# A change to a kernel

A Trainium2 kernel in Tile for eight cores. Each change is traced through the code before it is run; then its result is given, and at the end why.

## The reference

~~~python
import numpy as np
import jax
import jax.numpy as jnp
def _softmax(x, axis=-1):
    return jax.nn.softmax(x, axis=axis)
def _gelu(x):
    return jax.nn.gelu(x, approximate=True)
def _silu(x):
    return jax.nn.silu(x)
def _sigmoid(x):
    return jax.nn.sigmoid(x)
def _layernorm(x, axis=-1, eps=1e-05):
    m = jnp.mean(x, axis=axis, keepdims=True)
    v = jnp.var(x, axis=axis, keepdims=True)
    return (x - m) / jnp.sqrt(v + eps)
def _scatter_add(tgt, idx, src, axis=0):
    return tgt.at[idx].add(src)
def _segment_sum(src, seg, n):
    return jax.ops.segment_sum(src, seg, n)
kernel_name = 'mk_seq_preln_d1_jaxref_r8_d914cf'
def setup_float32(seed: int=0):
    np.random.seed(seed)
    _w = jnp.asarray
    def _L0_attn_setup():
        import jax, jax.numpy as jnp
        import numpy as np
        N_HEADS = 16
        HEAD_DIM = 64
        DIM = 128
        BATCH = 2
        SEQ = 256
        key = jax.random.key(0)
        ks = jax.random.split(key, 6)
        hd = N_HEADS * HEAD_DIM
        scale_in = 1.0 / np.sqrt(DIM)
        scale_out = 1.0 / np.sqrt(hd)
        return {'x': jax.random.normal(ks[0], (BATCH, SEQ, DIM), dtype=jnp.float32), 'Wq': jax.random.normal(ks[1], (DIM, hd), dtype=jnp.float32) * scale_in, 'Wk': jax.random.normal(ks[2], (DIM, hd), dtype=jnp.float32) * scale_in, 'Wv': jax.random.normal(ks[3], (DIM, hd), dtype=jnp.float32) * scale_in, 'Wo': jax.random.normal(ks[4], (hd, DIM), dtype=jnp.float32) * scale_out, 'bo': jnp.zeros((DIM,), dtype=jnp.float32)}
    _L0_attn_in = _L0_attn_setup()
    def _L0_ffn_setup():
        import jax, jax.numpy as jnp
        import numpy as np
        NUM_EXPERTS = 160
        TOP_K = 8
        ROUTED_SCALE = 2.5
        HIDDEN = 128
        INTER = 64
        key = jax.random.key(0)
        ks = jax.random.split(key, 7)
        B, S = (1, 256)
        return {'hidden_states': jax.random.normal(ks[0], (B, S, HIDDEN), dtype=jnp.float32), 'router_w': jax.random.normal(ks[1], (NUM_EXPERTS, HIDDEN), dtype=jnp.float32) * 0.02, 'expert_bias': jnp.zeros((NUM_EXPERTS,), dtype=jnp.float32), 'w_gate': jax.random.normal(ks[2], (NUM_EXPERTS, INTER, HIDDEN), dtype=jnp.float32) * 0.02, 'w_down': jax.random.normal(ks[3], (NUM_EXPERTS, HIDDEN, INTER), dtype=jnp.float32) * 0.02, 'w_gate_shared': jax.random.normal(ks[4], (INTER, HIDDEN), dtype=jnp.float32) * 0.02, 'w_down_shared': jax.random.normal(ks[5], (HIDDEN, INTER), dtype=jnp.float32) * 0.02}
    _L0_ffn_in = _L0_ffn_setup()
    _d = {'L0_attn_x': _L0_attn_in['x'], 'L0_attn_Wq': _L0_attn_in['Wq'], 'L0_attn_Wk': _L0_attn_in['Wk'], 'L0_attn_Wv': _L0_attn_in['Wv'], 'L0_attn_Wo': _L0_attn_in['Wo'], 'L0_attn_bo': _L0_attn_in['bo'], 'L0_ffn_router_w': _L0_ffn_in['router_w'], 'L0_ffn_expert_bias': _L0_ffn_in['expert_bias'], 'L0_ffn_w_gate': _L0_ffn_in['w_gate'], 'L0_ffn_w_down': _L0_ffn_in['w_down'], 'L0_ffn_w_gate_shared': _L0_ffn_in['w_gate_shared'], 'L0_ffn_w_down_shared': _L0_ffn_in['w_down_shared']}
    _x0 = _d['L0_attn_x']
    _d['L0_attn_x'] = jax.random.normal(jax.random.fold_in(jax.random.key(0), 1), (16, 256, 128), dtype=_x0.dtype)
    del _x0
    return _d
def reference_float32(L0_attn_x, L0_attn_Wq, L0_attn_Wk, L0_attn_Wv, L0_attn_Wo, L0_attn_bo, L0_ffn_router_w, L0_ffn_expert_bias, L0_ffn_w_gate, L0_ffn_w_down, L0_ffn_w_gate_shared, L0_ffn_w_down_shared):
    def _L0_attn_ref(x, Wq, Wk, Wv, Wo, bo):
        import jax, jax.numpy as jnp
        import numpy as np
        N_HEADS = 16
        HEAD_DIM = 64
        DIM = 128
        BATCH = 2
        SEQ = 256
        b, s, _ = x.shape
        q = (x @ Wq).reshape(b, s, N_HEADS, HEAD_DIM)
        k = (x @ Wk).reshape(b, s, N_HEADS, HEAD_DIM)
        v = (x @ Wv).reshape(b, s, N_HEADS, HEAD_DIM)
        dot = jnp.einsum('bihd,bkhd->bhik', q, k)
        w = jax.nn.softmax(dot / jnp.sqrt(jnp.float32(HEAD_DIM)), axis=-1)
        a = jnp.einsum('bhij,bjhd->bihd', w, v)
        a = a.reshape(b, s, N_HEADS * HEAD_DIM)
        return a @ Wo + bo
    def _L0_ffn_ref(hidden_states, router_w, expert_bias, w_gate, w_down, w_gate_shared, w_down_shared):
        import jax, jax.numpy as jnp
        import numpy as np
        NUM_EXPERTS = 160
        TOP_K = 8
        ROUTED_SCALE = 2.5
        HIDDEN = 128
        INTER = 64
        B, S, H = hidden_states.shape
        x = hidden_states.reshape(-1, H)
        T = x.shape[0]
        logits = x @ router_w.T + expert_bias[None, :]
        probs = jax.nn.sigmoid(logits)
        top_w, top_idx = jax.lax.top_k(probs, TOP_K)
        top_w = top_w / (jnp.sum(top_w, axis=-1, keepdims=True) + 1e-09)
        top_w = top_w * ROUTED_SCALE
        combine = jnp.zeros((T, NUM_EXPERTS), dtype=x.dtype)
        combine = combine.at[jnp.arange(T)[:, None], top_idx].set(top_w)
        h1 = jax.nn.silu(jnp.einsum('th,eih->eti', x, w_gate))
        h1w = h1 * combine.T[:, :, None]
        routed = jnp.einsum('eti,ehi->th', h1w, w_down)
        shared = jax.nn.silu(x @ w_gate_shared.T) @ w_down_shared.T
        return (routed + shared).reshape(B, S, H)
    x = L0_attn_x
    x = x + _L0_attn_ref(_layernorm(x, axis=-1), L0_attn_Wq, L0_attn_Wk, L0_attn_Wv, L0_attn_Wo, L0_attn_bo)
    x = x + _L0_ffn_ref(_layernorm(x, axis=-1), L0_ffn_router_w, L0_ffn_expert_bias, L0_ffn_w_gate, L0_ffn_w_down, L0_ffn_w_gate_shared, L0_ffn_w_down_shared)
    return x
_drawn_inputs = setup_float32
def setup_float32(seed=0):
    import zlib
    import numpy as np
    out = dict(_drawn_inputs(seed))
    spreads = {'L0_attn_bo': (0.0, 0.1), 'L0_ffn_expert_bias': (0.0, 0.578)}
    factors = {'L0_ffn_router_w': 3.685,
     'L0_ffn_w_gate': 3.522,
     'L0_ffn_w_down': 3.508,
     'L0_ffn_w_gate_shared': 3.117,
     'L0_ffn_w_down_shared': 3.07}
    for name, (base, spread) in spreads.items():
        noise = np.random.default_rng([zlib.crc32(name.encode()), seed]).standard_normal(out[name].shape)
        drawn = base * np.exp(spread * noise) if base else spread * noise
        out[name] = jnp.asarray(drawn.astype(out[name].dtype))
    for name, factor in factors.items():
        out[name] = (out[name] * factor).astype(out[name].dtype)
    return out
def setup_inputs():
    return {k: jnp.asarray(v).astype(jnp.bfloat16) for k, v in setup_float32(0).items()}
def reference(**inputs):
    out = reference_float32(**{k: v.astype(jnp.float32) for k, v in inputs.items()})
    return jax.tree.map(lambda v: v.astype(jnp.bfloat16), out)
~~~

## The kernel

This version passes the check below. Lines that stand in the diff are not repeated here, as marked.

~~~python
# ... lines 1 to 3 stand in the diff
BF = mybir.dt.bfloat16
F32 = mybir.dt.float32
# ... lines 6 to 11 stand in the diff
        "L0_attn_x": (MESH, None, None),
        "L0_ffn_w_gate": (MESH, None, None),
        "L0_ffn_w_down": (MESH, None, None),
    }
def kernel(tc, ins, outs):
    nc = tc.nc
    x_in = ins["L0_attn_x"]
    out = outs[0]
    NT, NB, H, D, E, NP = 4, 2, 16, 64, 160, 8
    groups = [list(range(8))]
    from contextlib import ExitStack
    ctx = ExitStack()
    with ctx:
# ... lines 25 to 51 stand in the diff
        rw_b = const.tile([32, 128], BF, name="rw_b")
        nc.sync.dma_start(out=rw_a[:], in_=ins["L0_ffn_router_w"][0:128, :])
        nc.sync.dma_start(out=rw_b[:], in_=ins["L0_ffn_router_w"][128:160, :])
        wo = const.tile([128, 8, 128], BF, name="wo")
        nc.sync.dma_start(out=wo[:], in_=ins["L0_attn_Wo"][:, :].rearrange("(k p) d -> p k d", p=128))
        wgs = const.tile([64, 128], BF, name="wgs")
        wds = const.tile([128, 64], BF, name="wds")
        nc.sync.dma_start(out=wgs[:], in_=ins["L0_ffn_w_gate_shared"][:, :])
        nc.sync.dma_start(out=wds[:], in_=ins["L0_ffn_w_down_shared"][:, :])
        eb_b = const.tile([128, E], BF, name="eb_b")
        nc.sync.dma_start(out=eb_b[:], in_=ins["L0_ffn_expert_bias"][:].partition_broadcast(128))
# ... lines 63 to 90 stand in the diff
                    scalar2=rs[:, i : i + 1],
# ... lines 92 to 300 stand in the diff
~~~

## The check

Each version is built for the chip and then run in the instruction-level simulator with its race detector on. The run must end, and the outputs must be finite and agree with the reference within bounds. A version can fail by a data race, a semaphore race, a deadlock, NaN or inf, wrong values, a read of memory that it has not written, or a refusal by the build. The simulator fills memory that was never written with NaN and refuses most reads of bytes that still belong to an earlier tile. Tile gives a tile its slot at its first write; tiles of one tag take their slots in the order in which the code first writes them, while other ready work may be reordered; a deadlock over slots is found when the kernel is built.

## Change 1, to the kernel above

~~~diff
--- before.py
+++ after.py
@@ -1,3 +1,4 @@
+import re
 import concourse.bass as bass
 from concourse import mybir
 from concourse.masks import make_identity
@@ -6,6 +7,23 @@
 ACTF = mybir.ActivationFunctionType
 ALU = mybir.AluOpType
 AX = mybir.AxisListType
+ORDER = """
+xT0 xTc0 xT1 q02 xTc1 k00 q02e k03 k10 k00e k03e q01 k10e k01 q01e q03 k01e q00 q03e k02 A1 k02e q00e v10 A3 E1 v10e v01 k13 wg1 v01e E3 q11
+A7 k13e wg0 wg1e q11e A4 v00 E7 wg0e wd1 wd0 v00e E4 k12 A2 wd0e B1 E2 wd1e A6 B4 N1 q12 E6 N4 A0 q13 q12e v31 E0 A5 k12e v11 q13e v31e B0
+v11e A14 N0 v20 E5 v30 v20e B3 B2 v30e N3 B6 A15 E14 N2 sw N6 T0 E15 swc A11 B7 T0e E11 B5 k11 N7 O0 k11e v21 A10 X0 v21e A13 N5 q10 E10 B11
+La0 T1 N11 E13 B14 A9 q10e B10 E9 Lb0 A12 T1e R0 E12 Rc0 A8 N14 L0 O1 Lg0 E8 N10 B9 G0 Ka0 Th0 B12 Pb0 N9 G1 U0 Kb0 B8 X1 B13 N12 C0 La1 S10
+N13 Ss0 gt0 G2 U1 C0e S20 B15 N8 U2 G3 N15 T2 U3 Lb1 gs0 G4 T2e R1 T3 U4 Rc1 G5 Sx0 T3e L1 S11 G6 U5 Lg1 O3 Ka1 U6 O2 M0 G7 X3 Ss1 X2 Th1 M1
+G8 Pb1 U7 S21 La2 D0 Sx1 D1 U8 M2 G9 La3 gt1 D2 U9 Kb1 gs1 G10 M3 C1 U10 G11 Lb3 C1e D3 U11 M4 G12 Lb2 R3 D4 M5 U12 G13 Rc3 M6 L3 R2 G14 U13
+Rc2 M7 L2 D5 U14 Lg2 D6 Lg3 M8 D7 Th2 Th3 Ka2 D8 Pb3 Pb2 M9 S13 gt2 G15 Ss3 gs2 G16 U15 M10 D9 Ka3 S12 U16 S23 D10 Sx3 G17 M11 Ss2 gt3 G18
+Kb3 U17 M12 S22 C3 gs3 U18 D11 C3e G19 M13 G20 U19 F0 D12 M14 D13 U20 Sx2 M15 G21 D14 Kb2 U21 M16 C2 M17 D15 C2e G22 D16 M18 U22 G23 M19 D17
+U23 G24 D18 U24 G25 D19 U25 G26 F1 M20 U26 G27 D20 M21 U27 G28 M22 D21 U28 G29 M23 D22 U29 M24 G30 D23 M25 U30 G31 M26 D24 U31 G32 M27 D25
+U32 G33 M28 D26 U33 G34 M29 D27 U34 G35 M30 D28 U35 D29 M31 G36 F2 M32 G37 U36 D30 D31 U37 M33 D32 M34 D33 M35 G38 G39 M36 U38 D34 D35 U39
+M37 D36 M38 D37 M39 D38 D39 F3
+"""
+ENG = dict(p.split(":") for p in """
+q00e:D k00e:A q01e:D k01e:A q02e:A k02e:A q03e:D k03e:D v00e:D v01e:D v10e:D v11e:A q10e:D k10e:A q11e:D k11e:D q12e:D k12e:D q13e:A k13e:D
+v20e:D v21e:A v30e:A v31e:D wg0e:D wd0e:D wg1e:A wd1e:D T0e:D C0e:D T1e:D C1e:D T2e:D C2e:D T3e:D C3e:D
+""".split())
 MESH = ("core_a", "core_b", "hbm")
 def input_shard_spec():
     return {
@@ -25,27 +43,25 @@
         const = ctx.enter_context(tc.tile_pool(name="const", bufs=1))
         work = ctx.enter_context(tc.tile_pool(name="work", bufs=2))
         pexp = ctx.enter_context(tc.tile_pool(name="pexp", bufs=5))
-        cbp = ctx.enter_context(tc.tile_pool(name="cbp", bufs=11))
-        moe = ctx.enter_context(tc.tile_pool(name="moe", bufs=4))
+        cbp = ctx.enter_context(tc.tile_pool(name="cbp", bufs=12))
+        moe = ctx.enter_context(tc.tile_pool(name="moe", bufs=3))
         dram = ctx.enter_context(tc.tile_pool(name="dram", bufs=1, space=bass.MemoryType.DRAM))
-        ps2 = ctx.enter_context(tc.tile_pool(name="ps2", bufs=3, space=bass.MemoryType.PSUM))
-        ps1 = ctx.enter_context(tc.tile_pool(name="ps1", bufs=2, space=bass.MemoryType.PSUM))
+        ps2 = ctx.enter_context(tc.tile_pool(name="ps2", bufs=2, space=bass.MemoryType.PSUM))
+        ps1 = ctx.enter_context(tc.tile_pool(name="ps1", bufs=4, space=bass.MemoryType.PSUM))
         x_sb = const.tile([128, NT, 128], BF, name="x_sb")
         nc.sync.dma_start(
             out=x_sb[:].rearrange("p (b t) d -> p b (t d)", b=2), in_=x_in[:, :, :].rearrange("b (p t) d -> p b (t d)", t=2)
         )
-        wg_n = const.tile([128, 10, 128], BF, name="wg_n")
-        nc.scalar.dma_start(
-            out=wg_n[:], in_=ins["L0_ffn_w_gate"][:, :, :].rearrange("(k a) i h -> (a i) k h", a=2)
-        )
-        wd_n = const.tile([128, 20, 64], BF, name="wd_n")
-        nc.sync.dma_start(out=wd_n[:], in_=ins["L0_ffn_w_down"][:, :, :].rearrange("e h i -> h e i"))
         wq = const.tile([128, 1024], BF, name="wq")
         wk = const.tile([128, 1024], BF, name="wk")
         wv = const.tile([128, 1024], BF, name="wv")
         nc.scalar.dma_start(out=wq[:], in_=ins["L0_attn_Wq"][:, :])
         nc.sync.dma_start(out=wk[:], in_=ins["L0_attn_Wk"][:, :])
         nc.scalar.dma_start(out=wv[:], in_=ins["L0_attn_Wv"][:, :])
+        wg_n = const.tile([128, 10, 128], BF, name="wg_n")
+        nc.sync.dma_start(out=wg_n[:], in_=ins["L0_ffn_w_gate"][:, :, :].rearrange("e i h -> (e i) h").rearrange("(p f) h -> p f h", f=10))
+        wd_n = const.tile([128, 20, 64], BF, name="wd_n")
+        nc.sync.dma_start(out=wd_n[:], in_=ins["L0_ffn_w_down"][:, :, :].rearrange("e h i -> h e i"))
         bo_b = const.tile([128, 128], BF, name="bo_b")
         nc.sync.dma_start(out=bo_b[:], in_=ins["L0_attn_bo"][:].partition_broadcast(128))
         rw_a = const.tile([128, 128], BF, name="rw_a")
@@ -63,28 +79,42 @@
         ident = const.tile([128, 128], BF, name="ident")
         make_identity(nc, ident[:])
         mhalf = const.tile([128, NT], F32, name="mhalf")
-        nc.vector.memset(mhalf[:], -0.5)
         warm = const.tile([128, 512], BF, name="warm")
-        nc.vector.memset(warm[:], 0.0)
-        va = const.tile([128, NT, H, 65], BF, name="va")
+        va = [[const.tile([128, 8, 65], BF, name=f"va{t}{h}") for h in range(2)] for t in range(NT)]
         wgsT = const.tile([128, 128], BF, name="wgsT")
         wdsT = const.tile([128, 128], BF, name="wdsT")
-        pwarm = ps2.tile([128, 2, 512], F32, name="pwarm", tag="two")
-        for i in range(10):
-            nc.tensor.matmul(pwarm[:, 0, :], lhsT=warm[:, 0:128], rhs=warm[:], start=True, stop=True)
-        def layernorm(src, dst, n):
-            st = work.tile([128, n, 6], F32, name="ln_st")
-            mv = work.tile([128, n, 2], F32, name="ln_mv")
+        xn = const.tile([128, NT, 128], BF, name="xn")
+        xnT = [const.tile([128, 256], BF, name=f"xnT{b}") for b in range(NB)]
+        wmine = [const.tile([128, 10, 128], BF, name=f"wmine{h}") for h in range(2)]
+        wallg = const.tile([128, 8, 1280], BF, name="wallg")
+        walld = const.tile([128, 8, 1280], BF, name="walld")
+        qT = [[const.tile([128, 2, 256], BF, name=f"qT{b}{h}") for h in range(4)] for b in range(NB)]
+        kT = [[const.tile([128, 2, 256], BF, name=f"kT{b}{h}") for h in range(4)] for b in range(NB)]
+        xb = [const.tile([128, 128], F32, name=f"xb{g}") for g in range(NT)]
+        rwT = const.tile([128, E], BF, name="rwT")
+        x1 = [const.tile([128, 128], F32, name=f"x1{g}") for g in range(NT)]
+        gs = [const.tile([128, 1], F32, name=f"gs{g}") for g in range(NT)]
+        x2T = [const.tile([128, 128], BF, name=f"x2T{g}") for g in range(NT)]
+        rcs = const.tile([128, NT, H], F32, name="rcs")
+        ob = [const.tile([128, 2, 128], BF, name=f"ob{b}") for b in range(NB)]
+        oall = [const.tile([128, 8, 256], BF, name=f"oall{b}") for b in range(NB)]
+        cbq = []
+        st = {}
+        def ln_stats(src, n):
+            stt = work.tile([128, n, 6], F32, name="ln_st", tag="ln_st")
+            mv = work.tile([128, n, 2], F32, name="ln_mv", tag="ln_mv")
             for i in range(n):
-                nc.vector.bn_stats(out=st[:, i, :], in_=src[:, i, :])
+                nc.vector.bn_stats(out=stt[:, i, :], in_=src[:, i, :])
             for i in range(n):
-                nc.vector.bn_aggr(out=mv[:, i, :], in_=st[:, i, :])
-            rs = work.tile([128, n], F32, name="ln_rs")
-            ve = work.tile([128, n], F32, name="ln_ve")
+                nc.vector.bn_aggr(out=mv[:, i, :], in_=stt[:, i, :])
+            ve = work.tile([128, n], F32, name="ln_ve", tag="ln_ve")
             nc.vector.tensor_scalar_add(ve[:], mv[:, :, 1], 1e-5)
+            rs = work.tile([128, n], F32, name="ln_rs", tag="ln_rs")
             nc.gpsimd.tensor_tensor(out=rs[:], in0=ve[:], in1=mhalf[:, 0:n], op=ALU.pow)
+            return mv, rs
+        def ln_apply(src, dst, n, mv, rs, eng=nc.vector):
             for i in range(n):
-                nc.vector.tensor_scalar(
+                eng.tensor_scalar(
                     out=dst[:, i, :],
                     in0=src[:, i, :],
                     scalar1=mv[:, i, 0:1],
@@ -92,209 +122,287 @@
                     op0=ALU.subtract,
                     op1=ALU.mult,
                 )
-        xn = const.tile([128, NT, 128], BF, name="xn")
-        layernorm(x_sb, xn, NT)
-        xnT = const.tile([128, 512], BF, name="xnT")
-        pt = ps1.tile([128, 512], BF, name="pt", tag="one")
-        for i in range(NT):
-            nc.tensor.transpose(pt[:, i * 128 : (i + 1) * 128], xn[:, i, :], ident[:])
-        nc.vector.tensor_copy(xnT[:], pt[:])
-        wmine = const.tile([128, 2, 10, 128], BF, name="wmine")
-        wflat = wmine[:].rearrange("p s k f -> p (s k) f")
-        for k0, k1 in ((0, 8), (8, 10), (10, 18), (18, 20)):
-            pw = ps1.tile([128, 8, 128], BF, name="pw", tag="one")
-            for k in range(k0, k1):
-                src = wg_n[:, k, :] if k < 10 else wd_n[:, 2 * (k - 10) : 2 * (k - 10) + 2, :].rearrange("p a i -> p (a i)")
-                nc.tensor.transpose(pw[:, k - k0, :], src, ident[:])
-            nc.scalar.copy(wflat[:, k0:k1, :], pw[:, 0 : k1 - k0, :])
-        wall = const.tile([128, 8, 2 * 10 * 128], BF, name="wall")
-        mine2 = wmine[:].rearrange("p s k f -> p (s k f)")
-        with tc.collective(replica_groups=groups, shared_outs=[wall[:]], sems=1) as cc:
-            (recv,) = cc.sems
-            inc = cc.remote_dma_broadcast_einops(wall[:], mine2, remote_sem=recv, repeat="R p f -> S p R f")
-            cc.wait_inc(recv, inc, acquire=[wall[:]])
-        def wgT(t):
-            r, k = divmod(t, 10)
-            return wall[:, r, k * 128 : (k + 1) * 128]
-        def wdT(t):
-            r, k = divmod(t, 10)
-            return wall[:, r, 1280 + k * 128 : 1280 + (k + 1) * 128]
-        qT = const.tile([128, NP, 512], BF, name="qT")
-        kT = const.tile([128, NP, 512], BF, name="kT")
-        for g in range(4):
-            for w, dst, eng in ((wq, qT, "a"), (wk, kT, "v")):
-                ps = ps2.tile([128, 2, 512], F32, name="qk", tag="two")
-                for j in range(2):
-                    p = 2 * g + j
-                    nc.tensor.matmul(ps[:, j, :], lhsT=w[:, p * 128 : (p + 1) * 128], rhs=xnT[:], start=True, stop=True)
-                if eng == "a":
-                    nc.scalar.copy(dst[:, 2 * g : 2 * g + 2, :], ps[:])
-                else:
-                    nc.vector.tensor_copy(dst[:, 2 * g : 2 * g + 2, :], ps[:])
-        nc.vector.memset(va[:, :, :, 64:65], 1.0)
-        for t in range(NT):
-            ps = ps2.tile([128, 2, 512], F32, name="vv", tag="two")
+        def evac(n, dst, src):
+            if ENG[n] == "A":
+                nc.scalar.copy(dst, src)
+            else:
+                nc.vector.tensor_copy(dst, src)
+        def xT(b):
+            pt = st["xT", b] = ps1.tile([128, 256], BF, name="pt", tag="one")
+            for i in range(2):
+                nc.tensor.transpose(pt[:, i * 128 : (i + 1) * 128], xn[:, 2 * b + i, :], ident[:])
+        def xTc(b):
+            nc.vector.tensor_copy(xnT[b][:], st.pop(("xT", b))[:])
+        def q(b, u, w=wq, key="q"):
+            ps = st[key, b, u] = ps1.tile([128, 2, 256], F32, name="qk", tag="one")
             for j in range(2):
-                nc.tensor.matmul(
-                    ps[:, j, :], lhsT=xnT[:, t * 128 : (t + 1) * 128], rhs=wv[:, j * 512 : (j + 1) * 512], start=True, stop=True
-                )
-            if t % 2 == 0:
-                nc.scalar.copy(va[:, t, :, 0:64], ps[:].rearrange("p a (h d) -> p (a h) d", d=64))
-            else:
-                nc.vector.tensor_copy(va[:, t, :, 0:64], ps[:].rearrange("p a (h d) -> p (a h) d", d=64))
-        xb = const.tile([128, NT, 128], F32, name="xb")
-        for i in range(NT):
-            nc.vector.tensor_tensor(out=xb[:, i, :], in0=x_sb[:, i, :], in1=bo_b[:], op=ALU.add)
-        rwT = const.tile([128, E], BF, name="rwT")
-        def small_weights():
+                p = 2 * u + j
+                nc.tensor.matmul(ps[:, j, :], lhsT=w[:, p * 128 : (p + 1) * 128], rhs=xnT[b][:], start=True, stop=True)
+        def k(b, u):
+            q(b, u, wk, "k")
+        def qe(b, u):
+            evac(f"q{b}{u}e", qT[b][u][:], st.pop(("q", b, u))[:])
+        def ke(b, u):
+            evac(f"k{b}{u}e", kT[b][u][:], st.pop(("k", b, u))[:])
+        def v(t, h):
+            ps = st["v", t, h] = ps1.tile([128, 512], F32, name="vv", tag="one")
+            tt = t % 2 * 128
+            nc.tensor.matmul(ps[:], lhsT=xnT[t // 2][:, tt : tt + 128], rhs=wv[:, h * 512 : (h + 1) * 512], start=True, stop=True)
+        def ve(t, h):
+            evac(f"v{t}{h}e", va[t][h][:, :, 0:64], st.pop(("v", t, h))[:].rearrange("p (h d) -> p h d", d=64))
+        def wg(h):
+            pw = st["wg", h] = ps1.tile([128, 5, 128], BF, name="pw", tag="one")
+            for i in range(5):
+                nc.tensor.transpose(pw[:, i, :], wg_n[:, 5 * h + i, :], ident[:])
+        def wd(h):
+            pw = st["wd", h] = ps1.tile([128, 5, 128], BF, name="pw", tag="one")
+            for i in range(5):
+                t = 5 * h + i
+                nc.tensor.transpose(pw[:, i, :], wd_n[:, 2 * t : 2 * t + 2, :].rearrange("p a i -> p (a i)"), ident[:])
+        def wge(h):
+            view = wmine[0][:].rearrange("p k f -> p (k f)").rearrange("p (q f) -> p f q", f=10)
+            evac(f"wg{h}e", view[:, 5 * h : 5 * h + 5, :], st.pop(("wg", h))[:])
+            gather("g")
+        def wde(h):
+            evac(f"wd{h}e", wmine[1][:, 5 * h : 5 * h + 5, :], st.pop(("wd", h))[:])
+            gather("d")
+        def gather(which):
+            st["n", which] = st.get(("n", which), 0) + 1
+            for i, (w, dst) in enumerate((("g", wallg), ("d", walld))):
+                if st.get(("n", w)) == 2 and (w == "g" or st.get(("n", "g")) == 3):
+                    st["n", w] = 3
+                    with tc.collective(replica_groups=groups, shared_outs=[dst[:]], sems=1) as cc:
+                        (recv,) = cc.sems
+                        inc = cc.remote_dma_broadcast_einops(
+                            dst[:], wmine[i][:].rearrange("p k f -> p (k f)"), remote_sem=recv, repeat="R p f -> S p R f"
+                        )
+                        cc.wait_inc(recv, inc, acquire=[dst[:]])
+        def sw():
             pr = ps1.tile([128, E], BF, name="pr", tag="one")
             nc.tensor.transpose(pr[:, 0:128], rw_a[:], ident[:])
             nc.tensor.transpose(pr[:, 128:160], rw_b[:], ident[0:32, 0:32])
-            nc.vector.tensor_copy(rwT[:], pr[:])
-            nc.vector.memset(wgsT[:], 0.0)
-            nc.vector.memset(wdsT[:], 0.0)
             pg = ps1.tile([128, 2, 128], BF, name="pg", tag="one")
             nc.tensor.transpose(pg[:, 0, 0:64], wgs[:], ident[0:64, 0:64])
             nc.tensor.transpose(pg[0:64, 1, :], wds[:], ident[:])
+            st["sw"] = pr, pg
+        def swc():
+            pr, pg = st.pop("sw")
+            nc.vector.tensor_copy(rwT[:], pr[:])
             nc.vector.tensor_copy(wgsT[:, 0:64], pg[:, 0, 0:64])
             nc.vector.tensor_copy(wdsT[0:64, :], pg[0:64, 1, :])
-        x1 = const.tile([128, NT, 128], F32, name="x1")
-        x2T = [const.tile([128, 256], BF, name=f"x2T{b}") for b in range(NB)]
-        cb = [[None] * 10 for b in range(NB)]
-        rcs = const.tile([128, NT, H], F32, name="rcs")
-        def attention(b):
-            cs = slice(b * 256, (b + 1) * 256)
-            at = work.tile([128, 2, 1024], BF, name="a_sb", tag="a_sb", bufs=1)
-            for g in range(4):
-                pT = []
+        def A(n):
+            g, u = divmod(n, 4)
+            b, it = divmod(g, 2)
+            ps = st["A", n] = ps2.tile([128, 2, 512], F32, name="s_ji", tag="two")
+            for pp in range(2):
                 for jt in range(2):
-                    ps = ps2.tile([128, 2, 512], F32, name="s_ji", tag="two")
-                    for pp in range(2):
-                        p = 2 * g + pp
-                        for o in range(2):
-                            r = slice(64 * o, 64 * o + 64)
-                            nc.tensor.matmul(
-                                ps[:, o, pp * 256 : (pp + 1) * 256],
-                                lhsT=kT[r, p, b * 256 + jt * 128 : b * 256 + jt * 128 + 128],
-                                rhs=qT[r, p, cs],
-                                start=True,
-                                stop=True,
-                            )
-                    e = pexp.tile([128, 2, 512], BF, name="pT", tag="pT")
-                    nc.scalar.activation(e[:], ps[:], ACTF.Exp, scale=0.125)
-                    pT.append(e)
-                for it in range(2):
-                    po = ps1.tile([128, 4, 65], F32, name="po", tag="one")
-                    for c in range(4):
-                        pp, o = divmod(c, 2)
-                        h = 4 * g + c
-                        for jt in range(2):
-                            nc.tensor.matmul(
-                                po[:, c, :],
-                                lhsT=pT[jt][:, o, pp * 256 + it * 128 : pp * 256 + it * 128 + 128],
-                                rhs=va[:, 2 * b + jt, h, :],
-                                start=(jt == 0),
-                                stop=(jt == 1),
-                            )
-                    rc = rcs[:, 2 * b + it, 4 * g : 4 * g + 4].unsqueeze(2)
-                    nc.vector.reciprocal(rc, po[:, :, 64:65])
-                    nc.vector.tensor_tensor(
-                        out=at[:, it, g * 256 : (g + 1) * 256].rearrange("p (c d) -> p c d", d=64),
-                        in0=po[:, :, 0:64],
-                        in1=rc.to_broadcast([128, 4, 64]),
-                        op=ALU.mult,
+                    for o in range(2):
+                        r = slice(64 * o, 64 * o + 64)
+                        c0 = (2 * pp + jt) * 128
+                        nc.tensor.matmul(
+                            ps[:, o, c0 : c0 + 128],
+                            lhsT=kT[b][u][r, pp, jt * 128 : jt * 128 + 128],
+                            rhs=qT[b][u][r, pp, it * 128 : it * 128 + 128],
+                            start=True,
+                            stop=True,
+                        )
+        def E_(n):
+            e = st["E", n] = pexp.tile([128, 2, 512], BF, name="pT", tag="pT")
+            nc.scalar.activation(e[:], st.pop(("A", n))[:], ACTF.Exp, scale=0.125)
+        def B(n):
+            g, u = divmod(n, 4)
+            b, it = divmod(g, 2)
+            e = st.pop(("E", n))
+            po = st["B", n] = ps1.tile([128, 4, 65], F32, name="po", tag="one")
+            for c in range(4):
+                pp, o = divmod(c, 2)
+                h = 4 * u + c
+                for jt in range(2):
+                    c0 = (2 * pp + jt) * 128
+                    nc.tensor.matmul(
+                        po[:, c, :],
+                        lhsT=e[:, o, c0 : c0 + 128],
+                        rhs=va[2 * b + jt][h // 8][:, h % 8, :],
+                        start=(jt == 0),
+                        stop=(jt == 1),
                     )
-            for it in range(2):
-                aT = work.tile([128, 8, 128], BF, name="aT", tag="aT")
-                pa = ps1.tile([128, 8, 128], BF, name="pa", tag="one")
-                for k in range(8):
-                    nc.tensor.transpose(pa[:, k, :], at[:, it, k * 128 : (k + 1) * 128], ident[:])
-                nc.vector.tensor_copy(aT[:], pa[:])
-                pw_ = ps1.tile([128, 128], F32, name="pwo", tag="one")
-                for k in range(8):
-                    nc.tensor.matmul(pw_[:], lhsT=aT[:, k, :], rhs=wo[:, k, :], start=(k == 0), stop=(k == 7))
-                nc.vector.tensor_tensor(out=x1[:, 2 * b + it, :], in0=pw_[:], in1=xb[:, 2 * b + it, :], op=ALU.add)
-        def router(b):
-            x2 = work.tile([128, 2, 128], BF, name="x2", tag="x2", bufs=2)
-            layernorm(x1[:, 2 * b : 2 * b + 2, :], x2, 2)
-            pt2 = ps1.tile([128, 256], BF, name="pt2", tag="one")
-            for it in range(2):
-                nc.tensor.transpose(pt2[:, it * 128 : (it + 1) * 128], x2[:, it, :], ident[:])
-            nc.vector.tensor_copy(x2T[b][:], pt2[:])
-            pl = ps1.tile([128, 2, E], F32, name="pl", tag="one")
-            for it in range(2):
-                nc.tensor.matmul(pl[:, it, :], lhsT=x2T[b][:, it * 128 : (it + 1) * 128], rhs=rwT[:], start=True, stop=True)
-            lg = work.tile([128, 2, E], F32, name="lg", tag="lg")
-            nc.vector.tensor_tensor(out=lg[:], in0=pl[:], in1=eb_b[:].unsqueeze(1).to_broadcast([128, 2, E]), op=ALU.add)
-            pb = work.tile([128, 2, E], F32, name="pb", tag="pb")
-            nc.scalar.activation(pb[:], lg[:], ACTF.Tanh, scale=0.5)
-            nc.vector.tensor_scalar(out=pb[:], in0=pb[:], scalar1=0.5, scalar2=0.5, op0=ALU.mult, op1=ALU.add)
-            t8 = work.tile([128, 2, 8], F32, name="t8", tag="t8")
-            rep = work.tile([128, 2, E], F32, name="rep", tag="rep")
-            for it in range(2):
-                nc.vector.max(out=t8[:, it, :], in_=pb[:, it, :])
-                nc.vector.match_replace(out=rep[:, it, :], in_to_replace=t8[:, it, :], in_values=pb[:, it, :], imm_value=-1.0)
-            ssum = work.tile([128, 2], F32, name="ssum", tag="ssum")
-            nc.vector.tensor_reduce(out=ssum[:], in_=t8[:], op=ALU.add, axis=AX.X)
-            nc.vector.tensor_scalar(out=ssum[:], in0=ssum[:], scalar1=1e-9, scalar2=0.4, op0=ALU.add, op1=ALU.mult)
-            nc.vector.reciprocal(ssum[:], ssum[:])
-            nc.vector.scalar_tensor_tensor(out=rep[:], in0=rep[:], scalar=0.0, in1=pb[:], op0=ALU.is_lt, op1=ALU.mult)
-            cw = work.tile([128, 2, E], BF, name="cw", tag="cw")
-            nc.vector.tensor_tensor(out=cw[:], in0=rep[:], in1=ssum[:].unsqueeze(2).to_broadcast([128, 2, E]), op=ALU.mult)
-            pc = ps1.tile([80, 2, 256], BF, name="pc", tag="one")
-            for it in range(2):
-                for a in range(2):
-                    nc.tensor.transpose(
-                        pc[:, a, it * 128 : (it + 1) * 128], cw[:, it, :].rearrange("p (k a) -> p a k", a=2)[:, a, :], ident[:]
-                    )
-            cT = work.tile([80, 2, 256], BF, name="cT", tag="cT", bufs=2)
-            nc.vector.tensor_copy(cT[:], pc[:])
-            cd = dram.tile([2, 80, 256], BF, name=f"cd{b}")
-            nc.sync.dma_start(out=cd[:, :, :].rearrange("a k t -> k a t"), in_=cT[:])
-            for q in range(10):
-                cbt = cbp.tile([128, 8, 256], BF, name="cbt", tag="cbt")
-                src = cd[:, q * 8 : (q + 1) * 8, :].rearrange("a k t -> a (k t)").unsqueeze(1).to_broadcast([2, 64, 2048])
+        def N(n):
+            g, u = divmod(n, 4)
+            if ("at", g) not in st:
+                st["at", g] = work.tile([128, 1024], BF, name="a_sb", tag="a_sb", bufs=4)
+            po = st.pop(("B", n))
+            rc = rcs[:, g, 4 * u : 4 * u + 4].unsqueeze(2)
+            nc.vector.reciprocal(rc, po[:, :, 64:65])
+            nc.vector.tensor_tensor(
+                out=st["at", g][:, u * 256 : (u + 1) * 256].rearrange("p (c d) -> p c d", d=64),
+                in0=po[:, :, 0:64],
+                in1=rc.to_broadcast([128, 4, 64]),
+                op=ALU.mult,
+            )
+        def T(g):
+            pa = st["T", g] = ps1.tile([128, 8, 128], BF, name="pa", tag="one")
+            at = st.pop(("at", g))
+            for i in range(8):
+                nc.tensor.transpose(pa[:, i, :], at[:, i * 128 : (i + 1) * 128], ident[:])
+        def Te(g):
+            st["aT", g] = work.tile([128, 8, 128], BF, name="aT", tag="aT")
+            evac(f"T{g}e", st["aT", g][:], st.pop(("T", g))[:])
+        def O(g):
+            aT = st.pop(("aT", g))
+            pw_ = st["O", g] = ps1.tile([128, 128], F32, name="pwo", tag="one")
+            for i in range(8):
+                nc.tensor.matmul(pw_[:], lhsT=aT[:, i, :], rhs=wo[:, i, :], start=(i == 0), stop=(i == 7))
+        def X(g):
+            nc.vector.tensor_tensor(out=x1[g][:], in0=st.pop(("O", g))[:], in1=xb[g][:], op=ALU.add)
+        def La(g):
+            st["ln", g] = ln_stats(x1[g][:].unsqueeze(1), 1)
+        def Lb(g):
+            x2 = st["x2", g] = work.tile([128, 1, 128], BF, name="x2", tag="x2")
+            ln_apply(x1[g][:].unsqueeze(1), x2, 1, *st.pop(("ln", g)))
+        def R(g):
+            pt = st["R", g] = ps1.tile([128, 128], BF, name="pt2", tag="one")
+            nc.tensor.transpose(pt[:], st.pop(("x2", g))[:, 0, :], ident[:])
+        def Rc(g):
+            nc.vector.tensor_copy(x2T[g][:], st.pop(("R", g))[:])
+        def L(g):
+            pl = st["L", g] = ps1.tile([128, E], F32, name="pl", tag="one")
+            nc.tensor.matmul(pl[:], lhsT=x2T[g][:], rhs=rwT[:], start=True, stop=True)
+        def Lg(g):
+            lg = st["lg", g] = work.tile([128, E], F32, name="lg", tag="lg")
+            nc.vector.tensor_tensor(out=lg[:], in0=st.pop(("L", g))[:], in1=eb_b[:], op=ALU.add)
+        def Th(g):
+            th = st["th", g] = work.tile([128, E], F32, name="th", tag="th")
+            nc.scalar.activation(th[:], st["lg", g][:], ACTF.Tanh, scale=0.5)
+        def Pb(g):
+            pb = st["pb", g] = work.tile([128, E], F32, name="pb", tag="pb")
+            nc.scalar.activation(pb[:], st.pop(("th", g))[:], ACTF.Copy, scale=0.5, bias=0.5)
+        def Ka(g):
+            lg = st["lg", g]
+            t8 = st["t8", g] = work.tile([128, 8], F32, name="t8", tag="t8")
+            nc.vector.max(out=t8[:], in_=lg[:])
+            rep = st["rep", g] = work.tile([128, E], F32, name="rep", tag="rep")
+            nc.vector.match_replace(out=rep[:], in_to_replace=t8[:], in_values=lg[:], imm_value=-3.0e38)
+        def Kb(g):
+            cw = st["cw", g] = work.tile([128, 8, 20], BF, name="cw", tag="cw")
+            rep, pb = st.pop(("rep", g)), st.pop(("pb", g))
+            for a in range(2):
+                nc.vector.scalar_tensor_tensor(
+                    out=cw[:].rearrange("p k (q a) -> p q k a", a=2)[:, :, :, a],
+                    in0=rep[:].rearrange("p (q k a) -> p q k a", k=8, a=2)[:, :, :, a],
+                    scalar=-2.9e38,
+                    in1=pb[:].rearrange("p (q k a) -> p q k a", k=8, a=2)[:, :, :, a],
+                    op0=ALU.is_lt,
+                    op1=ALU.mult,
+                )
+        def gt(g):
+            t = st["gt", g] = work.tile([128, 8], F32, name="gtt", tag="gtt")
+            nc.scalar.activation(t[:], st["t8", g][:], ACTF.Tanh, scale=0.5)
+        def gs_(g):
+            t = st.pop(("gt", g))
+            nc.vector.tensor_scalar(out=t[:], in0=t[:], scalar1=0.5, scalar2=0.5, op0=ALU.mult, op1=ALU.add)
+            nc.vector.tensor_reduce(out=gs[g][:], in_=t[:], op=ALU.add, axis=AX.X)
+            nc.vector.tensor_scalar(out=gs[g][:], in0=gs[g][:], scalar1=1e-9, scalar2=0.4, op0=ALU.add, op1=ALU.mult)
+            nc.vector.reciprocal(gs[g][:], gs[g][:])
+        def C(g):
+            cw = st.pop(("cw", g))
+            pc = st["C", g] = ps1.tile([20, 8, 128], BF, name="pc", tag="one")
+            for i in range(8):
+                nc.tensor.transpose(pc[:, i, :], cw[:, i, :], ident[:])
+        def Ce(g):
+            crow = work.tile([20, 8, 128], BF, name="crow", tag="crow")
+            evac(f"C{g}e", crow[:], st.pop(("C", g))[:])
+            st["crow", g] = crow
+            spread()
+        def spread():
+            while len(cbq) < 40 and ("crow", len(cbq) // 10) in st and len(cbq) - pos["m"] < 12:
+                crow, qq = st["crow", len(cbq) // 10], len(cbq) % 10
+                cbt = cbp.tile([128, 8, 128], BF, name="cbt", tag="cbt")
+                src = crow[2 * qq : 2 * qq + 2, :, :].rearrange("a k t -> a (k t)").unsqueeze(1).to_broadcast([2, 64, 1024])
                 nc.sync.dma_start(out=cbt[:].rearrange("p k t -> p (k t)"), in_=src)
-                cb[b][q] = cbt
-        ob = const.tile([128, NT, 128], BF, name="ob")
-        oall = const.tile([128, NB, 8, 256], BF, name="oall")
-        def moe_layer(b):
-            acc = ps1.tile([128, 2, 128], F32, name="acc", tag="one")
-            chunks = [[80]] + [list(range(c, c + 4)) for c in range(0, 80, 4)]
-            for ci, ch in enumerate(chunks):
-                n = len(ch)
-                z = ps2.tile([128, 4, 256], F32, name="z", tag="two")
-                for j, t in enumerate(ch):
-                    nc.tensor.matmul(z[:, j, :], lhsT=(wgT(t) if t < 80 else wgsT[:]), rhs=x2T[b][:], start=True, stop=True)
-                s = moe.tile([128, 4, 256], BF, name="s", tag="s")
-                nc.scalar.activation(s[:, 0:n, :], z[:, 0:n, :], ACTF.Silu)
-                if ch[0] < 80:
-                    hw = moe.tile([128, 4, 256], BF, name="hw", tag="hw")
-                    nc.vector.tensor_tensor(out=hw[:], in0=s[:], in1=cb[b][ch[0] // 8][:, ch[0] % 8 : ch[0] % 8 + 4, :], op=ALU.mult)
-                else:
-                    hw = s
-                for j, t in enumerate(ch):
-                    for it in range(2):
-                        nc.tensor.matmul(
-                            acc[:, it, :],
-                            lhsT=hw[:, j, it * 128 : (it + 1) * 128],
-                            rhs=(wdT(t) if t < 80 else wdsT[:]),
-                            start=(t == 80 and it == 0),
-                            stop=(t == 79 and it == 1),
-                        )
-            nc.vector.tensor_tensor(out=ob[:, 2 * b : 2 * b + 2, :], in0=acc[:], in1=x1[:, 2 * b : 2 * b + 2, :], op=ALU.add)
-            with tc.collective(replica_groups=groups, shared_outs=[oall[:, b]], sems=1) as cc:
+                cbq.append(cbt)
+        def S1(g):
+            z = st["S1", g] = ps1.tile([128, 128], F32, name="zs", tag="one")
+            nc.tensor.matmul(z[:], lhsT=wgsT[:], rhs=x2T[g][:], start=True, stop=True)
+        def Ss(g):
+            s = st["ss", g] = moe.tile([128, 128], BF, name="ss", tag="ss", bufs=2)
+            nc.scalar.activation(s[:], st.pop(("S1", g))[:], ACTF.Silu)
+        def S2(g):
+            ph = st["S2", g] = ps1.tile([128, 128], F32, name="ph", tag="one")
+            nc.tensor.matmul(ph[:], lhsT=st.pop(("ss", g))[:], rhs=wdsT[:], start=True, stop=True)
+        def Sx(g):
+            nc.vector.tensor_tensor(out=x1[g][:], in0=st.pop(("S2", g))[:], in1=x1[g][:], op=ALU.add)
+        def G(i):
+            g, c = divmod(i, 10)
+            z = st["z", i] = ps2.tile([128, 8, 128], F32, name="z", tag="two")
+            for j in range(8):
+                r, kk = divmod(8 * c + j, 10)
+                nc.tensor.matmul(z[:, j, :], lhsT=wallg[:, r, kk * 128 : (kk + 1) * 128], rhs=x2T[g][:], start=True, stop=True)
+        def U(i):
+            s = st["s", i] = moe.tile([128, 8, 128], BF, name="s", tag="s", bufs=12)
+            nc.scalar.activation(s[:], st.pop(("z", i))[:], ACTF.Silu)
+        def M(i):
+            hw = st["hw", i] = moe.tile([128, 8, 128], BF, name="hw", tag="hw")
+            nc.vector.tensor_tensor(out=hw[:], in0=st.pop(("s", i))[:], in1=cbq[i][:], op=ALU.mult)
+            pos["m"] = i + 1
+            spread()
+        def D_(i):
+            g, c = divmod(i, 10)
+            if c == 0:
+                st["acc", g] = ps1.tile([128, 128], F32, name="acc", tag="one")
+            hw = st.pop(("hw", i))
+            for j in range(8):
+                r, kk = divmod(8 * c + j, 10)
+                nc.tensor.matmul(
+                    st["acc", g][:],
+                    lhsT=hw[:, j, :],
+                    rhs=walld[:, r, kk * 128 : (kk + 1) * 128],
+                    start=(c == 0 and j == 0),
+                    stop=(c == 9 and j == 7),
+                )
+        def F(g):
+            b, it = divmod(g, 2)
+            nc.vector.scalar_tensor_tensor(
+                out=ob[b][:, it, :], in0=st.pop(("acc", g))[:], scalar=gs[g][:], in1=x1[g][:], op0=ALU.mult, op1=ALU.add
+            )
+            if it == 0:
+                return
+            with tc.collective(replica_groups=groups, shared_outs=[oall[b][:]], sems=1) as cc:
                 (recv,) = cc.sems
                 inc = cc.remote_dma_broadcast_einops(
-                    oall[:, b], ob[:, 2 * b : 2 * b + 2, :].rearrange("p a f -> p (a f)"), remote_sem=recv, repeat="R p f -> S p R f"
+                    oall[b][:], ob[b][:].rearrange("p a f -> p (a f)"), remote_sem=recv, repeat="R p f -> S p R f"
                 )
-                cc.wait_inc(recv, inc, acquire=[oall[:, b]])
+                cc.wait_inc(recv, inc, acquire=[oall[b][:]])
             dst = out[:, :, :].rearrange("(r b) (p t) d -> b p r (t d)", b=2, t=2)[b]
-            nc.sync.dma_start(out=dst, in_=oall[:, b])
-        attention(0)
-        small_weights()
-        router(0)
-        attention(1)
-        router(1)
-        moe_layer(0)
-        moe_layer(1)
+            nc.sync.dma_start(out=dst, in_=oall[b][:])
+        pos = {"m": 0}
+        stage = {
+            "xT": xT, "xTc": xTc, "q": q, "k": k, "v": v, "qe": qe, "ke": ke, "ve": ve, "wg": wg, "wd": wd, "wge": wge, "wde": wde,
+            "sw": sw, "swc": swc, "A": A, "E": E_, "B": B, "N": N, "T": T, "Te": Te, "O": O, "X": X, "La": La, "Lb": Lb, "R": R,
+            "Rc": Rc, "L": L, "Lg": Lg, "Th": Th, "Pb": Pb, "Ka": Ka, "Kb": Kb, "gt": gt, "gs": gs_, "C": C, "Ce": Ce, "S1": S1,
+            "Ss": Ss, "S2": S2, "Sx": Sx, "G": G, "U": U, "M": M, "D": D_, "F": F,
+        }
+        def run(name):
+            m = re.fullmatch(r"(S[12]|[A-Za-z]+)(\d*)(e?)", name)
+            fn, num, tail = m.groups()
+            args = [int(c) for c in num] if fn in ("q", "k", "v") else [int(num)] if num else []
+            stage[fn + tail](*args)
+        EN = mybir.EngineType
+        with tc.manual_schedule(engines={EN.PE, EN.Activation, EN.DVE}):
+            V, S = nc.vector.tensor_copy, nc.scalar.copy
+            nc.vector.memset(mhalf[:], -0.5)
+            nc.vector.memset(warm[:], 0.0)
+            for t in range(NT):
+                for h in range(2):
+                    nc.vector.memset(va[t][h][:, :, 64:65], 1.0)
+            nc.vector.memset(wgsT[:], 0.0)
+            nc.vector.memset(wdsT[:], 0.0)
+            pwarm = ps2.tile([128, 2, 512], F32, name="pwarm", tag="two")
+            for i in range(9):
+                nc.tensor.matmul(pwarm[:, 0, :], lhsT=warm[:, 0:128], rhs=warm[:], start=True, stop=True)
+            ln = [ln_stats(x_sb[:, 2 * b : 2 * b + 2, :], 2) for b in range(2)]
+            for b in range(2):
+                ln_apply(x_sb[:, 2 * b : 2 * b + 2, :], xn[:, 2 * b : 2 * b + 2, :], 2, *ln[b])
+            for i in range(NT):
+                nc.gpsimd.tensor_tensor(out=xb[i][:], in0=x_sb[:, i, :], in1=bo_b[:], op=ALU.add)
+            for name in ORDER.split():
+                run(name)
~~~

### Trace

1. Hunks in order.
 - `import re`, `ORDER` and `ENG`: a traced sequence and an evacuation engine per stage.
 - Pools: `cbp` 12, `moe` 3 (`s` 12, `ss` 2), `ps2` 2, `ps1` 4.
 - `wg_n` is loaded as `(p f) h`. The constants `va`, `qT`, `kT`, `xb`, `x1`, `x2T`, `ob` and `oall` are split into separate tiles, and `wall` becomes `wallg` and `walld`.
 - Layernorm is split into stats and apply; attention works per query tile.
 - The router takes its top 8 on logits, the normaliser `gs` moves to `F`, and combine rows go SBUF to SBUF by `crow`.
 - The shared expert moves to `S1`, `Ss`, `S2`, `Sx`; MoE chunks are eight tiles by 128 tokens.
 - Everything is issued under `tc.manual_schedule` for PE, Activation and DVE.

2. Space. A "two" tile is 4096 B, so `ps2` takes 2*2 banks and `ps1` takes 4, eight in all. SBUF constants come to about 105.6 KB, `work` about 23 KB, `pexp` 10240, `cbp` 24576, `moe` about 31 KB, near 195,000 B. That is well under the roughly 208 KiB usable.

3. Does every name parse? The regex gives `S13` -> `S1`,3; `Ss0` -> `Ss`; `xTc0` -> `xTc`; `q02e` -> `qe` with (0,2); `wg1e` -> `wge`; `gs0` -> `gs_`. `ENG` has all eight q, k and v entries, plus wg, wd, T and C. No lookup fails.

4. Does tag "one" ever need a fifth slot in traced order? First trips: xT0 1, xTc0 0, xT1 1, q02 2, xTc1 1, k00 2, q02e 1, k03 2, k10 3, k00e 2, k03e 1. Around the weights: v01, k13, wg1 make 3, v01e 2, q11 3, k13e 2, wg0 3, wg1e 2, q11e 1, v00 2, wg0e 1, wd1 2, wd0 3, v00e 2, k12 3. `sw` takes two slots: N2 leaves B6, then sw 3, N6 2, T0 3, swc 1.

5. The tight middle: X1 leaves B8; B13 2, C0 3 (after N12), S10 4, N13 3, Ss0 2, C0e 1, S20 2, B15 3, N8 2, N15 1. Later acc0 stays until F0, which is traced after D10: acc0, S12, S23, acc1 is 4, then Sx3 3, Ss2 2, S22 3, C3 4, C3e 3, F0 2. Four slots suffice.

6. Tag "two": A5 comes after E0, A14 makes two, E5 precedes A15. G0 and G1 follow E8; U0 precedes G2; at the end U37 precedes G39, so G38 and G39 hold both. Two suffice.

7. `pT` with 5: E1,E3,E7,E4; B1, then E2; B4, then E6; E0 makes 3,7,2,6,0; B0 precedes E5, five again. Later E8 makes 15,13,9,12,8, five. `a_sb` has four tiles in four slots. None overflows.

8. `hw` with 3: M5,M6,M7 wait until D5; M15,M16,M17 until D15; M17,M18,M19 after D16; M24,M25,M26 until D24; M34,M35,M36 until D34. All reach exactly three. `s`: U10 with M3 done holds 4..10, below 12. `aT`, `x2`, `th`, `pb`, `rep` and the layernorm tags hold at most two (La2, La3, Lb3, Lb2).

9. `cbt`: `len(cbq) - pos["m"] < 12`, so tile i is allocated only after M(i-12) is traced. C0e issues 0..9; C1e comes after M3 (pos 4) and issues 10..15; M7 reaches 19. C3e precedes C2e: is `crow` 2 missing at M20? C3e finds `("crow", 2)` absent and stops; C2e follows M17 (pos 18) and issues 20..29, before M20. Crow3 takes crow0's slot after cbt 9 was traced; crow2 takes crow1's, read by then. No cycle.

10. Producers before consumers: A1 follows q01e and k01e; A14 follows q12e and k12e; A13 follows k11e; A12 follows q10e. B3 follows v01e and v11e; B11 follows v21e and v31e; T0 follows N0..N3; T2 follows N8. L0 follows swc. Ones columns of `va` and zeros of `wgsT` and `wdsT` are memset before ORDER runs. Every read finds its writer.

11. Weights. Row e*64+i equals p*10+f; the transpose puts p in columns, and `view[:, f, q]` writes flat column q*10+f, which is that same row. So columns kk*128.. are experts 2kk and 2kk+1, and `wd` pairs the same two. `gather` emits `wallg` after the second wg evacuation and `walld` after the second wd one, because `st["n","g"]` is then 3. Each is issued once, in the same order on all cores.

12. Combine. Expert (q k a) is written at `cw[k, 2q+a]`; the transpose gives `crow[2q+a, k, t]`. The DMA reads rows `2*qq : 2*qq+2`, repeated 64 times, into partitions a*64+i; chunk c uses tile 8c+j at k=j. Is the SBUF source legal? The Trainium skill's DMA page requires partition movement through dim 0 only; here dim 0 steps one row, the middle step is 0, and the rest is inside the row. A repeated source is allowed there.

13. Router maths. Sigmoid is monotone, so logits pick the same eight. `rep` holds -3.0e38 at them, finite in fp32, and below -2.9e38 selects `pb`. `gs` is 1/(0.4*(sum+1e-9)), that is 2.5/sum, applied in `F` to the routed sum only; `x1` already holds the shared part from `Sx`. Each La/Lb pair is traced before the matching Sx, so the layernorm sees the unmodified `x1`. The values agree.

14. PSUM rules. In `A`, o picks the row half and also the bank (512 fp32), so different row tiles write different banks, as the skill's PSUM page demands. `acc` has a bank to itself: one `start` at c=0,j=0 then 79 adds. In `po` each c group closes before the next start. Every z or qk piece is within one bank. GpSimd's new `xb` adds read SBUF only. `F` has one PSUM tensor input.

15. Could cross-core waits lock? The weight gathers depend on the weight transposes and their evacuations; the pow for La on GpSimd may follow them but they do not need it. The F1 gather and its output DMA on SP may hold later cbt loads until the other cores reach F1, and F1 depends on nothing behind that wait. No loop forms. How `manual_schedule` treats the instructions of a collective is not visible here.

16. Forecast: no fault was found. Riskiest is the slot accounting under fixed order, closed by the four-slot peak falling at `C3e` and `F0` and by the `< 12` guard; next is the SBUF broadcast of `crow`, closed by its dim 0 slice. The version should pass, with residual doubt about the builder's manual schedule.

Verdict before the run: it passes the check (chance of passing: 80 in 100).

### Result

The version passed the check.

## Why change 1 passed

A near version gave wrong values:

~~~text
AssertionError: relative error 1.972571e-01 > 2e-2
assert 0.197257076985039 < 0.02
~~~

From that version to this one:

~~~diff
--- before.py
+++ after.py
@@ -312,9 +312,9 @@
             crow = work.tile([20, 8, 128], BF, name="crow", tag="crow")
             evac(f"C{g}e", crow[:], st.pop(("C", g))[:])
-            pos["pend"] += [(crow, qq) for qq in range(10)]
+            st["crow", g] = crow
             spread()
         def spread():
-            while pos["pend"] and len(cbq) - pos["m"] < 12:
-                crow, qq = pos["pend"].pop(0)
+            while len(cbq) < 40 and ("crow", len(cbq) // 10) in st and len(cbq) - pos["m"] < 12:
+                crow, qq = st["crow", len(cbq) // 10], len(cbq) % 10
                 cbt = cbp.tile([128, 8, 128], BF, name="cbt", tag="cbt")
                 src = crow[2 * qq : 2 * qq + 2, :, :].rearrange("a k t -> a (k t)").unsqueeze(1).to_broadcast([2, 64, 1024])
@@ -375,5 +375,5 @@
             dst = out[:, :, :].rearrange("(r b) (p t) d -> b p r (t d)", b=2, t=2)[b]
             nc.sync.dma_start(out=dst, in_=oall[b][:])
-        pos = {"m": 0, "pend": []}
+        pos = {"m": 0}
         stage = {
             "xT": xT, "xTc": xTc, "q": q, "k": k, "v": v, "qe": qe, "ke": ke, "ve": ve, "wg": wg, "wd": wd, "wge": wge, "wde": wde,
~~~

The near version broke the link between a chunk number and the group whose combine weights it multiplies. `M` takes `cbq[i]`, and `G` and `D_` read chunk i as group i // 10, whose sum `F` then takes. So `cbq` must be filled in group order, yet `ORDER` runs `C3e` before `C2e`.

The near version filled it in the order of the `Ce` calls: `pos["pend"] += [(crow, qq) for qq in range(10)]`, then `pop(0)`. At `C3e`, 20 tiles exist and `pos["m"]` is 13. Five tiles of `crow` 3 therefore become chunks 20 to 24, and `M13` to `M17` add 25 to 29. Group 2 is weighted with group 3's combine rows and group 3 with group 2's. Shapes, slots and waits all stay valid, so the values come out finite and wrong, as in the message `relative error 1.972571e-01 > 2e-2`.

The passing version stores `st["crow", g] = crow` and asks for `("crow", len(cbq) // 10) in st`. At `C3e` group 2 is absent, so the loop stops. `C2e`, with `pos["m"]` at 18, issues 20 to 29, and `M18` starts on 30 from `crow` 3. The rule comes from the code: the next tile's group is fixed by `len(cbq)`, not by arrival.

The trace in hindsight. The forecast was right. Step 9 decided it: it saw that "C3e precedes C2e", ran the guard with `pos` 18, and closed on the group lookup, which is the line the near version lacked.

Step 5 is false at "X1 leaves B8; B13 2". `B12` is traced before `N9` and read only by `N12`, so `X1` leaves `B12` and `B8`, `B13` makes 3, and `N12` brings it back to 2. The later counts stand, and the peak is still four. Step 1 is too wide at "Everything is issued under `tc.manual_schedule`": the input loads and `make_identity` stand before that block.

Step 15 left the handling of a collective under `manual_schedule` open; the pass settles that it builds and ends in the simulator. Its wording that the F1 gather may hold later `cbt` loads is too wide: `cc.wait_inc`, as called here, itself holds no engine, so what can hold SP is the output DMA, which reads `oall`. Its claim that no loop forms across cores is borne out by the run, which ended. A chip was not run.

To carry over. When a hand-written order runs per-group producers out of group order, check that any queue read by chunk number is filled by group key and not by order of arrival.
